# A change to a kernel

A Trainium2 kernel in raw Bass. Each change is traced through the code before it is run; then its result is given, and at the end why.

## The inputs

From the reference program:

~~~python
kernel_name = 'mk_xattn_seq_d1_seqx_r2_1ab7d9'
_drawn_inputs = setup_inputs
def setup_inputs(seed: int=0):
    np.random.seed(seed)
    _w = jnp.asarray
    def _rec_inputs():
        import jax
        import jax.numpy as jnp
        _rk = jax.random.key(seed)
        x = -0.000125 + 0.9999 * jax.random.normal(jax.random.fold_in(_rk, 1), (4, 1024, 1024), jnp.float32)
        _lenS = 1024 - jax.random.randint(jax.random.fold_in(_rk, 7), (4,), 0, max(1, 1024 // 4) + 1, jnp.int32)
        _lenS2 = 2048 - jax.random.randint(jax.random.fold_in(_rk, 8), (4,), 0, max(1, 2048 // 4) + 1, jnp.int32)
        _ctx_1024P = jax.random.normal(jax.random.fold_in(_rk, 11), (4, 16, 512), jnp.float32)
        _ctx_1024c = jax.random.dirichlet(jax.random.fold_in(_rk, 511), 0.3 * jnp.ones((16,), jnp.float32), (4, 2048))
        _ctx_1024t = jnp.einsum('bsk,bkd->bsd', _ctx_1024c, _ctx_1024P)
        _ctx_1024t = _ctx_1024t * jax.lax.rsqrt(jnp.mean(jnp.square(_ctx_1024t)) + 1e-12) * 0.953939
        ctx_1024 = 4.13588e-05 + 0.999923 * (_ctx_1024t + 0.3 * jax.random.normal(jax.random.fold_in(_rk, 611), (4, 2048, 512), jnp.float32))
        return (x, ctx_1024)
    x, ctx_1024 = _rec_inputs()
    def _L0_xattn_setup():
        import jax, jax.numpy as jnp
        import numpy as np
        EPS = 1e-06
        def _rmsnorm(x, w):
            var = jnp.mean(jnp.square(x), axis=-1, keepdims=True)
            return x * jax.lax.rsqrt(var + EPS) * w
        key = jax.random.key(seed)
        ks = jax.random.split(key, 6)
        B, N, M = (4, 2048, 1024)
        d_model, memory_dim = (1024, 512)
        hidden_states = jax.random.normal(ks[0], (B, N, d_model), dtype=jnp.float32)
        memory = jax.random.normal(ks[1], (B, M, memory_dim), dtype=jnp.float32)
        W_mem = jax.random.normal(ks[2], (d_model, memory_dim), dtype=jnp.float32) / np.sqrt(memory_dim)
        W_gate = jax.random.normal(ks[3], (d_model, 2 * d_model), dtype=jnp.float32) / np.sqrt(2 * d_model)
        b_gate = jax.random.normal(ks[4], (d_model,), dtype=jnp.float32) * 0.01
        norm_w = jnp.ones((d_model,), dtype=jnp.float32)
        return {'hidden_states': hidden_states, 'memory': memory, 'W_mem': W_mem, 'W_gate': W_gate, 'b_gate': b_gate, 'norm_w': norm_w}
    _L0_xattn_all = _L0_xattn_setup()
    _L0_xattn_in = {k: v for k, v in _L0_xattn_all.items() if k in ('W_mem', 'W_gate', 'b_gate', 'norm_w')}
    del _L0_xattn_all
    return {'x': x, 'ctx_1024': ctx_1024, 'L0_xattn_W_mem': _L0_xattn_in['W_mem'], 'L0_xattn_W_gate': _L0_xattn_in['W_gate'], 'L0_xattn_b_gate': _L0_xattn_in['b_gate'], 'L0_xattn_norm_w': _L0_xattn_in['norm_w']}
def setup_inputs(seed=0):
    import zlib
    import numpy as np
    out = dict(_drawn_inputs(seed))
    spreads = {'L0_xattn_norm_w': (1.0, 0.2)}
    factors = {'L0_xattn_b_gate': 50.71}
    for name, (base, spread) in spreads.items():
        noise = np.random.default_rng([zlib.crc32(name.encode()), seed]).standard_normal(out[name].shape)
        drawn = base * np.exp(spread * noise) if base else spread * noise
        out[name] = jnp.asarray(drawn.astype(out[name].dtype))
    for name, factor in factors.items():
        out[name] = (out[name] * factor).astype(out[name].dtype)
    return out
~~~

## The kernel

This version passes the check below. Parts that the changes do not touch are left out, as marked.

~~~python
from contextlib import ExitStack
import concourse.bass as bass
from concourse import mybir
ALU = mybir.AluOpType
ACT = mybir.ActivationFunctionType
AX_X = mybir.AxisListType.X
F32 = mybir.dt.float32
F32R = mybir.dt.float32r
P = 128
NQ = 4
SQ = 32
BANK = 512
HI, LO = 0, 1
PASSES = ((HI, HI), (HI, LO), (LO, HI))
RMS_EPS = 1e-6
def build(nc, x, mem, w_mem, w_gate, b_gate, norm_w, out):
    NB, N, D = x.shape
    _, M, C = mem.shape
    ROWS = NB * N
    NBLK = ROWS // BANK
    NUNIT = ROWS // P
    NPAIR = NUNIT // 2
    UPB = N // P
    DT = D // P
    CT = C // P
    MB = M // BANK
    TPB = BANK // P
    DH = D // BANK
    GB = D // BANK
    CHX = D // NQ
    CHC = C // NQ
    SCALE = float(D) ** -0.5
    assert C == BANK and M % BANK == 0 and MB == 4 and DT == 8 and UPB == 8 and DH == 2 and NBLK == 8
    x_rows = x.rearrange("b n d -> (b n) d")
    out_rows = out.rearrange("b n d -> (b n) d")
    q_dram = nc.dram_tensor("q_scratch", [NUNIT, P, CT * P], F32).ap()
    am_dram = nc.dram_tensor("am_scratch", [NUNIT, P, TPB * CHC], F32).ap()
    prob_dram = nc.dram_tensor("prob_scratch", [NUNIT, P, M], F32).ap()
    zx_dram = nc.dram_tensor("zx_scratch", [ROWS, D], F32).ap()
    wc_dram = nc.dram_tensor("wc_scratch", [P, CT, D], F32).ap()
    wm_dram = nc.dram_tensor("wm_scratch", [7, P, D], F32).ap()
    with ExitStack() as ctx:
        def sb(name, shape, dt):
            return ctx.enter_context(nc.sbuf_tensor(name, shape, dt))
        def sem(name):
            return ctx.enter_context(nc.semaphore(name))
        KW = 256
        R1 = sb("region_t", [P, 64 * KW], F32R)
        R2 = sb("region_n", [P, 64 * KW], F32R)
        R3 = sb("region_l", [P, 20 * KW], F32R)
        F = sb("region_f", [P, 48 * KW], F32)
        prob = sb("prob", [P, M], F32)
        am_out = sb("am_out", [P, C], F32)
        max_part = sb("max_part", [P, MB], F32)
        row_max = sb("row_max", [P, 1], F32)
        neg_max = sb("neg_max", [P, 1], F32)
        sum_part = sb("sum_part", [P, MB], F32)
        row_sum = sb("row_sum", [P, 1], F32)
        row_inv = sb("row_inv", [P, 1], F32)
        sq_mean = sb("sq_mean", [P, 2], F32)
        norm_eps = sb("norm_eps", [P, 1], F32)
        mean_sq = sb("mean_sq", [P, 2], F32)
        rstd = sb("rstd", [P, 2], F32)
        m_half = sb("minus_half", [P, 1], F32)
        f_tile = [F[:, 4 * KW * s:4 * KW * (s + 1)] for s in range(12)]
        f_half = [F[:, 2 * KW * s:2 * KW * (s + 1)] for s in range(24)]
        a_xt = R1[:, 32 * KW:64 * KW].rearrange("p (h t n) -> p h t n", h=2, t=DT)
        a_w = R2[:, 0:32 * KW].rearrange("p (h t c) -> p h t c", h=2, t=DT)
        a_in = F[:, 0:16 * KW]
        a_tf = F[:, 16 * KW:32 * KW]
        a_wf = F[:, 32 * KW:48 * KW].rearrange("p (t c) -> p t c", t=DT)
        a_ef = F[:, 32 * KW:48 * KW]
        a_wc = prob[:].rearrange("p (c n) -> p c n", c=CT)
        a_q = prob[:].rearrange("p (u c n) -> p u c n", u=TPB, c=CT)
        HT = DT // 2
        raw_b = R3[:, 0:16 * KW].rearrange("p (k n) -> p k n", k=2)
        ef_x, ef_y = a_ef[:, 0:8 * KW], a_ef[:, 8 * KW:16 * KW]
        def slot_of(region, lo):
            return region[:, lo * KW:(lo + 16) * KW].rearrange("p (h t n) -> p h t n", h=2, t=HT)
        w_b11, w_b21 = slot_of(R1, 0), slot_of(R1, 16)
        w_b22, w_t3 = slot_of(R2, 32), slot_of(R2, 48)
        w_t2 = a_w[:, :, 0:HT, :]
        w_t1, w_t4 = a_xt[:, :, 0:HT, :], a_xt[:, :, HT:DT, :]
        late = a_w[:, :, HT:DT, :]
        A11, A12, S2, S1, S3, A22, S4 = range(7)
        NPROD = 7
        z_w = (w_b11, w_b21, w_t2, w_t1, w_t3, w_t4, w_b22)
        z_x = [R3[:, 4 * KW * s:4 * KW * (s + 1)].rearrange("p (h t n) -> p h t n", h=2, t=HT) for s in range(5)]
        z_x += [late[:, :, s, :].rearrange("p h (t n) -> p h t n", t=HT) for s in range(2)]
        z_raw = f_tile[0:2]
        z_xt = f_tile[2:4]
# ... lines 92 to 96 left out
        z_s1, z_s2 = f_half[20], f_half[21]
        z_s3, z_s4 = prob[:, 0:BANK], prob[:, BANK:2 * BANK]
        z_bias = (am_out[:], f_half[22])
        b_mt = R1[:, :].rearrange("p (j h t m) -> p j h t m", j=MB, h=2, t=CT)
        b_mn = R2[:, :].rearrange("p (j h s c) -> p j h s c", j=MB, h=2, s=TPB)
        b_pt = R3[:, 0:16 * KW].rearrange("p (h k n) -> p h k n", h=2, k=MB * TPB)
        b_q = R3[:, 16 * KW:20 * KW].rearrange("p (h c n) -> p h c n", c=CT, h=2)
        b_q1 = R3[:, 12 * KW:16 * KW].rearrange("p (h c n) -> p h c n", c=CT, h=2)
        b_in = [F[:, 8 * KW * s:8 * KW * (s + 1)] for s in range(4)]
        b_tf = [f_tile[s] for s in (8, 9, 0, 1, 2, 3, 4, 5)]
        MN_SLOT = (3, 0, 1, 2)
        b_px = F[:, 40 * KW:48 * KW]
        q_f, q_first = am_out[:], (prob[:, 2 * BANK:3 * BANK], prob[:, 3 * BANK:4 * BANK])
        CH = CT // 2
        CB = CH * P
        NGROUP = 3
        def group_of(region, lo, blocks):
            return region[:, lo * KW:(lo + 2 * blocks) * KW].rearrange("p (h f) -> p h f", h=2)
        at_12 = [group_of(R3, 16, 2), group_of(R3, 2, 2)]
        at_s = [group_of(R1, 56, 4), group_of(R3, 6, 4)]
        at_22 = [group_of(R3, 0, 1), group_of(R3, 14, 1)]
        def at_operand(par, i):
            k = {A11: 0, A12: 1, S1: 0, S3: 1, S2: 2, S4: 3, A22: 0}[i]
            group = at_12 if i in (A11, A12) else at_22 if i == A22 else at_s
            return group[par][:, :, CB * k:CB * (k + 1)]
# ... lines 122 to 125 left out
        ORDER = (A11, S1, S2, A12, S3, S4, A22)
        def slot_w(region, n):
            return region[:, 8 * n * KW:8 * (n + 1) * KW].rearrange("p (h t n) -> p h t n", h=2, t=CH)
        c_w = [[slot_w(region, n) for n in range(NPROD)] for region in (R1, R2)]
        f_block = [F[:, (8 + 4 * k) * KW:(12 + 4 * k) * KW] for k in range(8)]
        f_wraw = F[:, 8 * KW:24 * KW]
        m_b11, m_b12, m_b21, m_b22 = f_block[4:8]
        m_t1, m_t3, m_t2, m_t4 = f_block[0:4]
        c_b11, c_t1, c_t2, c_b21, c_t3, c_b22, c_t4, c_b12 = f_block
        m_order = (m_b11, m_t1, m_t2, m_b21, m_t3, m_b22, m_t4)
        c_gate = [prob[:], F[:, 40 * KW:48 * KW]]
        c_u = [F[:, 8 * KW:16 * KW], F[:, 16 * KW:24 * KW]]
        c_nw = f_block[4]
        c_ain = f_block[7]
        c_xres = F[:, 28 * KW:36 * KW]
        c_square = R2[:, 56 * KW:60 * KW]
        def quad(tile, u, h):
            return tile[:, D * u + BANK * h:D * u + BANK * (h + 1)]
        def unit_tile(tile, u):
            return tile[:, D * u:D * (u + 1)]
        bank = [ctx.enter_context(nc.psum_tensor(f"bank{i}", [P, BANK], F32)) for i in range(7)]
        ps_t = bank[4:6]
        ps_am = bank[6]
        za, zb, zf, cb, ca, cf = bank[0:6]
        z_a, z_b, z_c, z_d = bank[0:4]
        const_ready = sem("const_ready")
        w_loaded, g0_loaded = [sem(f"w_loaded{h}") for h in range(3)], [sem(f"g0_loaded{h}") for h in range(3)]
        w_hi, w_ready, g0_tile_t = sem("w_hi"), sem("w_ready"), sem("g0_tile_t")
        x0_tile_hi, x0_tile_ready = sem("x0_tile_hi"), sem("x0_tile_ready")
        half_loaded, half_t = [sem(f"half_loaded{s}") for s in range(2)], sem("half_t")
        xt_hi, xt_ready = sem("xt_hi"), sem("xt_ready")
        q_half, q_done, q_ready = sem("q_half"), sem("q_done"), sem("q_ready")
        block_stored = sem("block_stored")
        raw_stored = [sem(f"raw_stored{k}") for k in range(2)]
        w7_sum, w7_hi, w7_ready = sem("w7_sum"), sem("w7_hi"), sem("w7_ready")
        zraw_loaded, bias_loaded = [sem(f"zraw_loaded{u}") for u in range(2)], [sem(f"bias_loaded{h}") for h in range(2)]
        zt_t, z_sum, z_hi, z_ready = sem("zt_t"), sem("z_sum"), sem("z_hi"), sem("z_ready")
        z_prod, z_ev = sem("z_prod"), sem("z_ev")
        zx_stored = [sem(f"zx_stored{i}") for i in range(3)]
        mt_loaded = [sem(f"mt_loaded{j}") for j in range(MB)]
        mn_loaded = [sem(f"mn_loaded{j}") for j in range(MB)]
        mt_t, mt_hi, mt_ready = sem("mt_t"), sem("mt_hi"), sem("mt_ready")
        mn_hi, mn_ready = sem("mn_hi"), sem("mn_ready")
        q_first_loaded = [sem(f"q_first_loaded{u}") for u in range(2)]
        uq_loaded, uq_hi, uq_ready = sem("uq_loaded"), sem("uq_hi"), sem("uq_ready")
        s_done, max_done, max_all, neg_ready = sem("s_done"), sem("max_done"), sem("max_all"), sem("neg_ready")
        exp_done, sum_done, inv_done = sem("exp_done"), sem("sum_done"), sem("inv_done")
# ... lines 173 to 188 left out
        HALVES = ("G1a", "G1b", "X0a", "X0b", "E0a", "X1a", "X1b", "E0b", "X2a", "X2b", "E1a", "X3a", "X3b", "E1b",
                  "X4a", "X4b", "X5a", "X5b", "X6a", "X6b", "X7a", "X7b")
        BLOCKS = ("G0", "G1", "X0", "X1", "X2", "X3", "X4", "X5", "X6", "X7")
        NBLOCKS = len(BLOCKS)
        LAST = NBLOCKS - 1
        def nth(name):
            return HALVES.index(name) + 1
        def load_quadrants(eng, dst, src, width, signal, part=(0, 1)):
            chunk = width // NQ
            lo, hi = chunk // part[1] * part[0], chunk // part[1] * (part[0] + 1)
            v = dst.rearrange("p (b f) -> p b f", f=chunk)
            for q in range(NQ):
                eng.dma_start(v[SQ * q:SQ * (q + 1), :, lo:hi],
                              src[:, chunk * q + lo:chunk * q + hi].rearrange("(b i) f -> i b f", i=SQ)
                              ).then_inc(signal, 16)
        def transpose_blocks(dst, src, tiles, part=(0, 1)):
            ts = slice(tiles // part[1] * part[0], tiles // part[1] * (part[0] + 1))
            return nc.vector.transpose(dst.rearrange("p (t b i) -> p t b i", t=tiles, i=SQ)[:, ts],
                                       src.rearrange("p (b t j) -> p t b j", t=tiles, j=SQ)[:, ts])
        def tile_count(own, halves, t):
            return (halves, t // HT + 1) if t % HT == HT - 1 else (own, t - t // HT + 1)
        def tile_of_tf(t):
            return a_tf[:, BANK * t:BANK * (t + 1)]
        LEAD = ((0, 2), (2, 4), (4, 8))
        def lead_of(t):
            return t // 2 if t < HT else 2
        def w_piece(lead, n):
            lo, hi = LEAD[lead]
            src = a_wf.rearrange("p t (q c j) -> p t c q j", q=NQ, j=SQ)
            if lead == 2:
                ts, c = slice(lo, hi), n
                return (src[:, ts, c], *(a_w[:, part, ts, P * c:P * (c + 1)].rearrange("p t (q j) -> p t q j", q=NQ)
                                         for part in (HI, LO)))
            t, cs = lo + n // 2, range(2 * (n % 2), 2 * (n % 2) + 2)
            return (src[:, t, cs[0]:cs[1] + 1],
                    *(a_w[:, part, t, P * cs[0]:P * (cs[1] + 1)].rearrange("p (c q j) -> p c q j", q=NQ, j=SQ)
                      for part in (HI, LO)))
        def w_count(t, c):
            return 2 * t + c // 2 + 1 if t < HT else 2 * HT + c + 1
        def quarter(v):
            return v.rearrange("p (t n) -> p t n", t=HT)
        HPJ = 2
        MTS = MB * HPJ
        MN_FIRST = 2
        MN_EARLY = 2
        def mt_half(part, h):
            w = BANK // HPJ
            return b_mt[:, h // HPJ, part, :, w * (h % HPJ):w * (h % HPJ + 1)]
        def tf_half(h, first=False):
            return (mt0_tf if first else b_tf)[h].rearrange("p (t m) -> p t m", t=CT)
        def minus_hi(dst, src, hi):
            return nc.vector.tensor_tensor(dst, src, hi.bitcast(F32), ALU.subtract)
        def q_tile(unit_tile):
            return unit_tile.rearrange("p h c n -> p h (c n)")
        FIRST = (A11, A12, S3, S2, S1, A22, S4)
# ... lines 244 to 246 left out
        NEV = 8
        W7 = {A11: 1, A12: 2, A22: 7, S4: 3, S3: 4, S2: 5, S1: 6}
        SUM = {S1: 1, S3: 2, S2: 3, S4: 4}
# ... lines 250 to 252 left out
        GATE = {(0, 0): 1, (1, 1): 2, (0, 1): 3, (1, 0): 4}
        NGEV = 6
        block = ctx.enter_context(nc.Block())
        @block.sync
        def _(sp):
# ... lines 258 to 280 left out
            def store_raw(k):
                sp.wait_ge(half_t, nth(("E0a", "E0b")[k]))
                sp.dma_start(raw_b[:, k].bitcast(F32), (ef_x, ef_y)[k]).then_inc(raw_stored[k], 16)
            def store_wc(k):
                sp.wait_ge(q_ready, CT * (k + 1))
                sp.dma_start(wc_dram[:, :, BANK * k:BANK * (k + 1)], a_wc).then_inc(block_stored, 16)
            def store_q(n):
                sp.wait_ge(q_ready, (n + (GB + 1)) * CT)
                sp.dma_start(q_dram[n * TPB:(n + 1) * TPB].rearrange("u p f -> p u f"),
                             a_q.rearrange("p u c n -> p u (c n)")).then_inc(block_stored, 16)
# ... lines 291 to 314 left out
            def load_zraw(pair, u):
                load_quadrants(sp, z_raw[u], x_rows[bass.ds((pair * 2 + u) * P, P), :], D, zraw_loaded[u])
            def load_bias(h):
                half = b_gate[BANK * h:BANK * (h + 1)].rearrange("(a d) -> a d", a=1)
                sp.dma_start(z_bias[h], half.to_broadcast([P, BANK])).then_inc(bias_loaded[h], 16)
# ... lines 320 to 331 left out
            store_q(7)
            def store_zx(pair, u, cols, count, signal):
                sp.wait_ge(z_ev, pair * NEV + count)
                sp.dma_start(zx_dram[bass.ds((pair * 2 + u) * P, P), cols], z_out[u][:, cols]
                             ).then_inc(signal, 16)
            def pair_sp(p, loads=True):
                store_zx(p, 0, slice(0, BANK), EV_C11, zx_stored[0])
                if loads:
                    sp.wait_ge(zt_t, p * 2 + 5)
                    load_zraw(p + 3, 0)
                store_zx(p, 1, slice(0, D), EV_C21, zx_stored[2])
                if loads:
                    sp.wait_ge(zt_t, p * 2 + 6)
                    load_zraw(p + 3, 1)
                store_zx(p, 0, slice(BANK, D), EV_C12, zx_stored[1])
# ... lines 347 to 350 left out
            def load_mt(b, j, dst=None):
                load_quadrants(sp, b_in[j] if dst is None else dst, mem[b, BANK * j:BANK * (j + 1), :], C, mt_loaded[j])
            def load_mn(b, j):
                v = b_in[MN_SLOT[j]].rearrange("p (s c) -> p s c", s=TPB)
                for q in range(NQ):
                    r = M // NQ * q + P * j
                    sp.dma_start(v[SQ * q:SQ * (q + 1)],
                                 mem[b, r:r + P, :].rearrange("(s i) c -> i s c", i=SQ)).then_inc(mn_loaded[j], 16)
# ... lines 359 to 363 left out
            def load_q(unit):
                sp.dma_start(q_f, q_dram[unit]).then_inc(uq_loaded, 16)
            def store_am(i):
                sp.wait_ge(am_ready, i + 1)
                v = am_dram[i].rearrange("(q i) (b c) -> b i q c", q=NQ, b=TPB)
                for b in range(TPB):
                    sp.dma_start(v[b], am_out[SQ * b:SQ * (b + 1), :].rearrange("i (q c) -> i q c", q=NQ)
                                 ).then_inc(am_stored, 16)
# ... lines 372 to 389 left out
            def mn_slot_free(b, j):
                if j == 0:
                    sp.wait_ge(mt_t, b * MTS + MTS)
                else:
                    sp.wait_ge(mt_ready, b * MTS + HPJ * (j + 1))
            def exchange(unit, first=False):
                def there(j):
                    sp.wait_ge(exp_done, unit * MB + j + 1)
                    cols = slice(BANK * j, BANK * (j + 1))
                    sp.dma_start(prob_dram[unit, :, cols], prob[:, cols]).then_inc(p_stored[j], 16)
                def back(j):
                    sp.wait_ge(p_stored[j], (unit + 1) * 16)
                    if j == 0 and not first:
                        sp.wait_ge(pt_t, unit * MB)
                    sp.dma_start(b_px[SQ * j:SQ * (j + 1)].rearrange("i (b m) -> i b m", b=TPB),
                                 prob_dram[unit, :, BANK * j:BANK * (j + 1)].rearrange("(b i) m -> i b m", i=SQ)
                                 ).then_inc(px_loaded, 16)
# ... lines 407 to 421 left out
            def load_q_after_next(i, first=False):
                if not first:
                    sp.wait_ge(am_stored, i * 64)
                sp.wait_ge(s_done, (i + 2) * MB)
                load_q(i + 2)
            def step_sp(i, unit_after_next=True, softmax=True, first=False):
                if unit_after_next:
                    load_q_after_next(i, first)
                if softmax:
                    exchange(i + 1)
                store_am(i)
            def load_next_mt(b, j):
                sp.wait_ge(mn_ready, (b + 1) * MB)
                load_mt(b + 1, j)
            def load_next_mn(b, j):
                mn_slot_free(b + 1, j)
                load_mn(b + 1, j)
# ... lines 439 to 457 left out
            LB = (NB - 1) * UPB
# ... lines 459 to 473 left out
            def load_am(p):
                sp.dma_start(c_ain.rearrange("p (u f) -> p u f", u=2),
                             am_dram[bass.ds(p * 2, 2)].rearrange("u p f -> p u f")).then_inc(ain_loaded, 32)
            def load_zx(p, par):
                sp.dma_start(c_gate[par].rearrange("p (u d) -> p u d", u=2),
                             zx_dram[bass.ds(p * (2 * P), 2 * P), :].rearrange("(u p) d -> p u d", u=2)
                             ).then_inc(zx_loaded[par], 16)
            def store_out(p, par, u):
                sp.wait_ge(out_ready, p * 2 + (u + 1))
                sp.dma_start(out_rows[bass.ds(p * (2 * P) + u * P, P), :], unit_tile(c_u[par], u)
                             ).then_inc(out_stored[par][u], 16)
# ... lines 485 to 499 left out
            def load_xres(p):
                sp.dma_start(c_xres.rearrange("p (u d) -> p u d", u=2),
                             x_rows[bass.ds(p * (2 * P), 2 * P), :].rearrange("(u p) d -> p u d", u=2)
                             ).then_inc(xres_loaded, 16)
            load_xres(0)
            sp.wait_ge(am_stored, 64 * NUNIT)
            def pair_out(p, par, ahead=True, stored=True, am_ahead=True):
                if ahead:
                    sp.wait_ge(gc_ev, p * NGEV)
                    load_zx(p + 1, 1 - par)
                sp.wait_ge(fused_done, p * 2)
                load_xres(p)
                if stored:
                    for u in range(2):
                        store_out(p - 2, par, u)
                if am_ahead:
                    sp.wait_ge(ca_t, p * 2 + 4)
                    load_am(p + 2)
            sp.wait_ge(ca_t, 4)
            load_am(2)
            pair_out(1, 1, stored=False)
            with sp.Fori(1, NPAIR // 2 - 1) as i:
                for par in range(2):
                    pair_out(i * 2 + par, par)
            pair_out(NPAIR - 2, 0, am_ahead=False)
            pair_out(NPAIR - 1, 1, ahead=False, am_ahead=False)
            for u in range(2):
                store_out(NPAIR - 2, 0, u)
            store_out(NPAIR - 1, 1, 0)
            for n, h in enumerate((1, 0)):
                sp.wait_ge(out_ready, NUNIT + n)
                sp.dma_start(out_rows[ROWS - P:ROWS, BANK * h:BANK * (h + 1)], quad(c_u[1], 1, h)
                             ).then_inc(out_stored[1][1], 16)
            for u in range(2):
                sp.wait_ge(out_stored[0][u], 16 * (NPAIR // 2))
                sp.wait_ge(out_stored[1][u], 16 * (NPAIR // 2 + u))
        @block.gpsimd
        def _(pool):
            nc.gpsimd.memset(m_half[:], -0.5).then_inc(const_ready, 1)
            nc.gpsimd.memset(norm_eps[:], RMS_EPS).then_inc(const_ready, 1)
            pool.wait_ge(const_ready, 2)
            def inverse_root(p, u, last=0):
                pool.wait_ge(sq_done, p * 2 + (u + 1 + last))
                nc.gpsimd.tensor_tensor(mean_sq[:, u:u + 1], sq_mean[:, u:u + 1], norm_eps[:], ALU.add
                                        ).then_inc(var_done, 1)
                pool.wait_ge(var_done, p * 2 + (u + 1))
                nc.gpsimd.tensor_tensor(rstd[:, u:u + 1], mean_sq[:, u:u + 1], m_half[:], ALU.pow
                                        ).then_inc(rstd_done, 1)
            def pair_pool(p, par):
                for u in range(2):
                    inverse_root(p, u)
            with pool.Fori(0, NPAIR // 2 - 1) as i:
                for par in range(2):
                    pair_pool(i * 2 + par, par)
            pair_pool(NPAIR - 2, 0)
            inverse_root(NPAIR - 1, 0)
            inverse_root(NPAIR - 1, 1, last=2)
        @block.scalar
        def _(act):
            def split_w(lead):
                act.wait_ge(w_loaded[lead], 16 * NQ)
                for n in range(CT):
                    src, hi, _ = w_piece(lead, n)
                    nc.scalar.copy(hi, src).then_inc(w_hi, 1)
            def split_half(half):
                n = DT // 2 * BANK
                nc.scalar.copy(a_xt[:, HI, DT // 2 * half:DT // 2 * (half + 1), :].rearrange("p t n -> p (t n)"),
                               a_tf[:, n * half:n * (half + 1)]).then_inc(xt_hi, 1)
            def evacuate(k, c):
                if c == 0 and k > 0:
                    act.wait_ge(block_stored, 16 * k)
                act.wait_ge(q_done, k * CT + c + 1)
                if k < GB:
                    nc.scalar.copy(a_wc[:, c], bank[c][:]).then_inc(q_ready, 1)
                else:
                    nc.scalar.copy(a_q[:, :, c, :], bank[c][:].rearrange("p (u n) -> p u n", u=TPB)
                                   ).then_inc(q_ready, 1)
            def w7_split(i, src):
                nc.scalar.copy(z_w[i][:, HI], quarter(src)).then_inc(w7_hi, 1)
            for t in range(DT):
                if t == LEAD[lead_of(t)][0]:
                    split_w(lead_of(t))
                act.wait_ge(g0_tile_t, t + 1)
                signal, _ = tile_count(x0_tile_hi, xt_hi, t)
                nc.scalar.copy(a_xt[:, HI, t, :], tile_of_tf(t)).then_inc(signal, 1)
            for k in range(LAST):
                following = BLOCKS[k + 1]
# ... lines 587 to 605 left out
            def z_split(q, i, free=True):
                if i in SUM:
                    act.wait_ge(z_sum, q * len(SUM) + SUM[i])
                else:
                    act.wait_ge(zt_t, q * 2 + (2 if i == A22 else 1))
                if free:
                    act.wait_ge(z_prod, q * NPROD + (i + 1 - NPROD))
                nc.scalar.copy(z_x[i][:, HI], quarter(z_f[i])).then_inc(z_hi, 1)
            act.wait_ge(w7_sum, 3)
            for i in FIRST[0:3]:
# ... lines 616 to 632 left out
            def mt_split(b, halves, first=False):
                for h in halves:
                    act.wait_ge(mt_t, b * MTS + h + 1)
                    nc.scalar.copy(mt_half(HI, h), tf_half(h, first)).then_inc(mt_hi, 1)
            def mn_split(b, j):
                act.wait_ge(mn_loaded[j], (b + 1) * (16 * NQ))
                nc.scalar.copy(b_mn[:, j, HI].rearrange("p s c -> p (s c)"), b_in[MN_SLOT[j]]).then_inc(mn_hi, 1)
            def q_split_first(u, dst):
                act.wait_ge(q_first_loaded[u], 16)
                nc.scalar.copy(q_tile(dst)[:, HI], q_first[u]).then_inc(uq_hi, 1)
            def q_split(unit):
                act.wait_ge(uq_loaded, unit * 16 - 16)
                nc.scalar.copy(q_tile(b_q)[:, HI], q_f).then_inc(uq_hi, 1)
            def exps(unit, stored=True):
                act.wait_ge(neg_ready, unit + 1)
                if stored:
                    for j in range(MB):
                        act.wait_ge(p_stored[j], unit * 16)
                for j in range(MB):
                    nc.scalar.activation(prob[:, BANK * j:BANK * (j + 1)], bank[j][:], ACT.Exp, bias=neg_max[:],
                                         scale=SCALE, accum_out=sum_part[:, j:j + 1]).then_inc(exp_done, 1)
            def wcm_split(g, ns):
                for n in ns:
                    if g == 0:
                        act.wait_ge(wc_sum, 4)
                        act.wait_ge(s_done, (NUNIT - 1) * MB + n // 2 + 1)
                    else:
                        act.wait_ge(wm_loaded[n], 16)
                        act.wait_ge(av_done, (NUNIT - 1) * MB + n // 2 + 1)
                    nc.scalar.copy(c_w[g][n][:, HI].rearrange("p t n -> p (t n)"), f_block[n]).then_inc(wcm_hi, 1)
            def split_at(par, group, src):
                nc.scalar.copy(group[par][:, HI], src).then_inc(ca_hi, 1)
            def step_act(i, mn_of=None, mt_of=None, mn_next=None, softmax=True, first=False, weights=False,
                         unit_after_next=True):
# ... lines 667 to 718 left out
            LB = (NB - 1) * UPB
# ... lines 720 to 722 left out
            def seed_z(p):
                act.wait_ge(gz_prod, p * NPROD + 1)
                nc.scalar.copy(zb[:], za[:]).then_inc(gz_seed, 1)
            def gate(p, par, u, h, ev):
                act.wait_ge(gz_ev, p * NGEV + ev)
                v = quad(c_gate[par], u, h)
                nc.scalar.activation(v, v, ACT.Sigmoid).then_inc(gate_done, 1)
            def copy_c(p, product, dst, ps):
                act.wait_ge(gc_prod, p * NPROD + product)
                nc.scalar.copy(dst, ps[:]).then_inc(gc_copy, 1)
            def square(p, par, u, wait=True):
                act.wait_ge(fused_done, p * 2 + (u + 1))
                if u or wait:
                    act.wait_ge(sq_done, p * 2 + u)
                nc.scalar.activation(c_square, unit_tile(c_u[par], u), ACT.Square, scale=float(D) ** -0.5,
                                     accum_out=sq_mean[:, u:u + 1]
                                     ).then_inc(sq_done, 1)
# ... lines 740 to 796 left out
        def _(dve):
            def split_w(lead):
                for n in range(CT):
                    dve.wait_ge(w_hi, lead * CT + n + 1)
                    src, hi, lo = w_piece(lead, n)
                    minus_hi(lo, src, hi).then_inc(w_ready, 1)
            def transpose_half(name, dst=a_tf):
                n, h = nth(name) - 1, "ab".index(name[2])
                dve.wait_ge(half_loaded[n % 2], (n // 2 + 1) * (16 * NQ))
                nc.vector.transpose(
                    dst.rearrange("p (t b i) -> p t b i", t=DT, i=SQ)[:, HT * h:HT * (h + 1)],
                    a_in.rearrange("p (b t j) -> p t b j", t=DT, j=SQ)[:, HT * (n % 2):HT * (n % 2 + 1)]
                    ).then_inc(half_t, 1)
            def split_half(count, half):
                dve.wait_ge(xt_hi, count)
                n = DT // 2 * BANK
                sl = slice(DT // 2 * half, DT // 2 * (half + 1))
                minus_hi(a_xt[:, LO, sl, :].rearrange("p t n -> p (t n)"), a_tf[:, n * half:n * (half + 1)],
                         a_xt[:, HI, sl, :].rearrange("p t n -> p (t n)")).then_inc(xt_ready, 1)
            def w7_split(i, src):
                dve.wait_ge(w7_hi, W7[i])
                minus_hi(z_w[i][:, LO], quarter(src), z_w[i][:, HI]).then_inc(w7_ready, 1)
            def raw(k):
                return raw_b[:, k].bitcast(F32)
            def z_transpose(q, u):
                dve.wait_ge(zraw_loaded[u], q * (16 * NQ) + 16 * NQ)
                transpose_blocks(z_xt[u], z_raw[u], DT).then_inc(zt_t, 1)
            def z_add(dst, a, b, op):
                nc.vector.tensor_tensor(z_f[dst], a, b, op).then_inc(z_sum, 1)
            def z_sums(q):
                dve.wait_ge(zt_t, q * 2 + 2)
                z_add(S1, z_a21, z_f[A22], ALU.add)
                z_add(S3, z_f[A11], z_a21, ALU.subtract)
                dve.wait_ge(z_sum, q * len(SUM) + SUM[S1])
                z_add(S2, z_f[S1], z_f[A11], ALU.subtract)
            def z_last_sum(q):
                dve.wait_ge(z_sum, q * len(SUM) + SUM[S2])
                z_add(S4, z_f[A12], z_f[S2], ALU.subtract)
            def z_split(q, i, at=None):
                dve.wait_ge(z_hi, q * NPROD + (i if at is None else at) + 1)
                minus_hi(z_x[i][:, LO], quarter(z_f[i]), z_x[i][:, HI]).then_inc(z_ready, 1)
            for lead in range(len(LEAD)):
                split_w(lead)
                dve.wait_ge(g0_loaded[lead], 16 * NQ)
                tiles = range(*LEAD[lead])
                def transpose_tile(t):
                    transpose_blocks(a_tf, a_in, DT, part=(t, DT)).then_inc(g0_tile_t, 1)
                transpose_tile(tiles[0])
                for t in tiles:
# ... lines 846 to 848 left out
                    signal, _ = tile_count(x0_tile_ready, xt_ready, t)
                    minus_hi(a_xt[:, LO, t, :], tile_of_tf(t), a_xt[:, HI, t, :]).then_inc(signal, 1)
            dve.wait_ge(xt_ready, 1)
            transpose_half("G1a")
# ... lines 853 to 894 left out
            def z_split_first(*ids):
                for i in ids:
                    z_split(0, i, FIRST.index(i))
# ... lines 898 to 909 left out
            def z_out_tile(u, h):
                return z_out[u][:, BANK * h:BANK * (h + 1)]
            def ev(p, product, dst, ps, other, own=0, stored=None):
                dve.wait_ge(z_prod, p * NPROD + product + 1)
                if own:
                    dve.wait_ge(z_ev, p * NEV + own)
                if stored is not None:
                    dve.wait_ge(zx_stored[stored], p * 16)
                nc.vector.tensor_tensor(dst, ps[:], other, ALU.add).then_inc(z_ev, 1)
            def pair_dve(p, following=True, after=True, stored=True, between=lambda i: None):
                def split(i):
                    if following:
                        z_split(p + 1, i)
                    between(i)
# ... lines 924 to 981 left out
            def second_sums(i):
                if i == 1:
                    dve.wait_ge(z_ready, 2 * NPROD)
                    z_sums(2)
                    z_last_sum(2)
                if i == 2:
                    dve.wait_ge(z_sum, 3 * len(SUM))
# ... lines 989 to 1004 left out
            def mt_split(b, h, first=False):
                dve.wait_ge(mt_hi, b * MTS + h + 1)
                minus_hi(mt_half(LO, h), tf_half(h, first), mt_half(HI, h)).then_inc(mt_ready, 1)
            def mn_split(b, j):
                dve.wait_ge(mn_hi, b * MB + j + 1)
                minus_hi(b_mn[:, j, LO].rearrange("p s c -> p (s c)"), b_in[MN_SLOT[j]],
                         b_mn[:, j, HI].rearrange("p s c -> p (s c)")).then_inc(mn_ready, 1)
            def q_split_first(u, dst):
                dve.wait_ge(uq_hi, u + 1)
                minus_hi(q_tile(dst)[:, LO], q_first[u], q_tile(dst)[:, HI]).then_inc(uq_ready, 1)
            def q_split(unit):
                dve.wait_ge(uq_hi, unit + 1)
                minus_hi(q_tile(b_q)[:, LO], q_f, q_tile(b_q)[:, HI]).then_inc(uq_ready, 1)
            def block_max(unit, j):
                dve.wait_ge(s_done, unit * MB + j + 1)
                nc.vector.reduce_max(max_part[:, j:j + 1], bank[j][:], AX_X).then_inc(max_done, 1)
            def unit_max(unit):
                dve.wait_ge(max_done, unit * MB + MB)
                nc.vector.reduce_max(row_max[:], max_part[:], AX_X).then_inc(max_all, 1)
                dve.wait_ge(max_all, unit + 1)
                nc.vector.tensor_scalar(neg_max[:], row_max[:], -SCALE, None, ALU.mult).then_inc(neg_ready, 1)
            def unit_sum(unit):
                dve.wait_ge(exp_done, unit * MB + MB)
                nc.vector.reduce_sum(row_sum[:], sum_part[:], AX_X).then_inc(sum_done, 1)
            def unit_inverse(unit):
                dve.wait_ge(sum_done, unit + 1)
                nc.vector.reciprocal(row_inv[:], row_sum[:]).then_inc(inv_done, 1)
            def normalise_am(i, split):
                dve.wait_ge(av_done, i * MB + MB)
                if split:
                    dve.wait_ge(uq_ready, i + 3)
                else:
                    dve.wait_ge(am_stored, i * 64)
                dve.wait_ge(inv_done, i + 1)
                nc.vector.tensor_scalar(am_out[:], ps_am[:], row_inv[:], None, ALU.mult).then_inc(am_ready, 1)
            def pt_transpose(i, g):
                if g >= 2:
                    dve.wait_ge(pt_ready, i * MB + g - 1)
                v = b_px.rearrange("p (b k j) -> p k b j", b=TPB, j=SQ)
                nc.vector.transpose(ps_t[g % 2][:].rearrange("p (k b i) -> p k b i", k=TPB, i=SQ),
                                    v[:, TPB * g:TPB * (g + 1)]).then_inc(pt_t, 1)
            def wcm_split(g, ns):
                for n in ns:
                    dve.wait_ge(wcm_hi, g * NPROD + n + 1)
                    w = c_w[g][n]
                    minus_hi(w[:, LO].rearrange("p t n -> p (t n)"), f_block[n],
                             w[:, HI].rearrange("p t n -> p (t n)")).then_inc(wcm_ready, 1)
            def block_op(dst, a, b, op, signal):
                nc.vector.tensor_tensor(dst, a, b, op).then_inc(signal, 1)
            def transpose_wm(kh, ch):
                src = f_wraw.rearrange("p (b t j) -> p t b j", t=CT, j=SQ)
                nb = BANK // SQ
                nc.vector.transpose(f_block[4 + 2 * kh + ch].rearrange("p (t b i) -> p t b i", t=CH, i=SQ),
                                    src[:, CH * kh:CH * (kh + 1), nb * ch:nb * (ch + 1)]).then_inc(wm_t, 1)
            def sums_of_weights(b11, b12, b21, b22, t1, t2, t3, t4, signal):
                block_op(t1, b12, b11, ALU.subtract, signal)
                block_op(t3, b22, b12, ALU.subtract, signal)
                dve.wait_ge(signal, 1)
                block_op(t2, b22, t1, ALU.subtract, signal)
                dve.wait_ge(signal, 3)
                block_op(t4, b21, t2, ALU.subtract, signal)
            def transpose_am(p, src):
                dve.wait_ge(ain_loaded, (p + 1) * 32)
                for u in range(2):
                    transpose_blocks(atf[:, C * u:C * (u + 1)], src[u], CT).then_inc(ca_t, 1)
            def sums_of_am(p):
                a11, a12, a21, a22, s1, s3, s2, s4 = atf_block
                dve.wait_ge(ca_t, p * 2 + 2)
                block_op(s1, a21, a22, ALU.add, ca_sum)
                block_op(s3, a11, a21, ALU.subtract, ca_sum)
                dve.wait_ge(ca_sum, p * 4 + 1)
                block_op(s2, s1, a11, ALU.subtract, ca_sum)
                dve.wait_ge(ca_sum, p * 4 + 3)
                block_op(s4, a12, s2, ALU.subtract, ca_sum)
            def split_at(p, n, par, group, src):
                dve.wait_ge(ca_hi, p * NGROUP + n)
                minus_hi(group[par][:, LO], src, group[par][:, HI]).then_inc(ca_ready, 1)
            c_ain_units = [c_ain[:, C * u:C * (u + 1)] for u in range(2)]
            def gate_part(p, par, product, ps, u, h, opened=0):
                dve.wait_ge(gz_prod, p * NPROD + product)
                if opened:
                    dve.wait_ge(gz_ev, p * NGEV + opened)
                v = quad(c_gate[par], u, h)
                nc.vector.tensor_tensor(v, ps[:], v, ALU.add).then_inc(gz_ev, 1)
            def context_part(p, par, product, copied, ps, u, h):
                dve.wait_ge(gc_prod, p * NPROD + product)
                dve.wait_ge(gc_copy, p * 3 + copied)
                v = quad(c_u[par], u, h)
                nc.vector.tensor_tensor(v, ps[:], v, ALU.add).then_inc(gc_ev, 1)
            def gated(p, par, u, h, src, product=0, opened=0):
                if product:
                    dve.wait_ge(gc_prod, p * NPROD + product)
                if opened:
                    dve.wait_ge(gc_ev, p * NGEV + opened)
                dve.wait_ge(gate_done, p * 4 + GATE[u, h])
                nc.vector.tensor_tensor(quad(c_u[par], u, h), src, quad(c_gate[par], u, h), ALU.mult
                                        ).then_inc(gc_ev, 1)
            def scale(p, par, u):
                dve.wait_ge(rstd_done, p * 2 + (u + 1))
                v = unit_tile(c_u[par], u)
                nc.vector.scalar_tensor_tensor(out=v, in0=v, scalar=rstd[:, u:u + 1], in1=c_nw, op0=ALU.mult,
                                               op1=ALU.mult).then_inc(out_ready, 1)
            def residual_unit(p, par, u):
                dve.wait_ge(xres_loaded, p * 16 + 16)
                dve.wait_ge(gc_ev, p * NGEV + (U12, U21)[u])
                v = unit_tile(c_u[par], u)
                nc.vector.tensor_tensor(v, v, unit_tile(c_xres, u), ALU.add).then_inc(fused_done, 1)
# ... lines 1112 to 1195 left out
            def block_first(i):
                if i == 2:
                    mt_transpose(0, 0, first=True)
                if i == 3:
                    mt_transpose(0, 1, first=True)
# ... lines 1201 to 1242 left out
            LB = (NB - 1) * UPB
# ... lines 1244 to 1253 left out
            def first_operands():
                dve.wait_ge(wc_loaded, 16 * 4)
                sums_of_weights(c_b11, c_b12, c_b21, c_b22, c_t1, c_t2, c_t3, c_t4, wc_sum)
                transpose_am(0, c_ain0)
                sums_of_am(0)
            step_dve(LB + 5, last=first_operands)
            step_dve(LB + 6, weights=True, unit_after_next=False)
            def first_gate():
                dve.wait_ge(zx_loaded[0], 16)
                gate_part(0, 0, 2, zf, 1, 1)
                gate_part(0, 0, 3, za, 0, 1)
                gate_part(0, 0, 4, zb, 0, 0)
                wcm_split(1, range(0, 4))
                split_at(0, 3, 0, at_22, atf_22)
# ... lines 1268 to 1288 left out
            LP = NPAIR - 1
            pair_c(LP - 1, 0, NPAIR // 2 - 1)
            pair_c(LP, 1, NPAIR // 2 - 1, following=False)
            def residual(u, h, count):
                v = quad(c_u[1], u, h)
                dve.wait_ge(gc_ev, LP * NGEV + count)
                nc.vector.tensor_tensor(v, v, quad(c_xres, u, h), ALU.add).then_inc(fused_done, 1)
            def last_square(h, count):
                v = quad(c_u[1], 1, h)
                dve.wait_ge(fused_done, 2 * LP + count)
                nc.vector.tensor_tensor_reduce(out=quad(c_gate[0], 1, h), in0=v, in1=v, scale=1.0 / D, scalar=0.0,
                                               op0=ALU.mult, op1=ALU.add, accum_out=sum_part[:, h:h + 1]
                                               ).then_inc(sq_done, 1)
# ... lines 1302 to 1317 left out
            for h in (1, 0):
                v = quad(c_u[1], 1, h)
                nc.vector.scalar_tensor_tensor(out=v, in0=v, scalar=rstd[:, 1:2], in1=c_nw[:, BANK * h:BANK * (h + 1)],
                                               op0=ALU.mult, op1=ALU.mult).then_inc(out_ready, 1)
        @block.tensor
        def _(pe):
            def product(dst, lhs, rhs, first, last):
                for n, (a, b) in enumerate(PASSES):
                    mm = nc.tensor.matmul(dst, lhs(a), rhs(b), start=first and n == 0,
                                          stop=last and n == len(PASSES) - 1)
                return mm
            def block_q0():
                for t in range(DT):
                    pe.wait_ge(*tile_count(x0_tile_ready, xt_ready, t))
                    for c in range(CT):
                        if t <= HT:
                            pe.wait_ge(w_ready, w_count(t, c))
                        mm = product(bank[c][:], lambda a: a_w[:, a, t, P * c:P * (c + 1)],
                                     lambda b: a_xt[:, b, t, :], t == 0, t == DT - 1)
                        if t == DT - 1:
                            mm.then_inc(q_done, 1)
                    if t == HT - 1:
                        mm.then_inc(q_half, 1)
            def block_q(k):
                for half in range(2):
                    pe.wait_ge(xt_ready, k * 2 + half + 1)
                    for c in range(CT):
                        if half == 0:
                            pe.wait_ge(q_ready, (k - 1) * CT + c + 1)
                        tiles = range(DT // 2 * half, DT // 2 * (half + 1))
                        for t in tiles:
                            mm = product(bank[c][:], lambda a: a_w[:, a, t, P * c:P * (c + 1)],
                                         lambda b: a_xt[:, b, t, :], t == 0, t == DT - 1)
                        if half == 1:
                            mm.then_inc(q_done, 1)
                    if half == 0:
                        mm.then_inc(q_half, 1)
            block_q0()
            with pe.Fori(1, NBLOCKS) as k:
                block_q(k)
            def z_product(p, i, ps, opens, closes, first):
                pe.wait_ge(z_ready, p * NPROD + (FIRST.index(i) if first else i) + 1)
                for t in range(HT):
                    for n, (a, b) in enumerate(PASSES):
                        mm = nc.tensor.matmul(ps[:], z_x[i][:, a, t, :], z_w[i][:, b, t, :],
                                              start=opens and t == 0 and n == 0,
                                              stop=closes and t == HT - 1 and n == len(PASSES) - 1,
                                              skip_group_check=True)
                mm.then_inc(z_prod, 1)
            def pair_pe(p, first=False):
                def free(c, before, count):
                    if first:
                        pe.wait_ge(q_ready, LAST * CT + c + 1)
                    else:
                        pe.wait_ge(z_ev, p * NEV + (count - NEV))
                def weights(i):
                    if first:
                        pe.wait_ge(w7_ready, W7[i])
                free(0, p, EV_S3)
# ... lines 1377 to 1399 left out
            def scores(unit, j, q=b_q):
                for t in range(CT):
                    mm = product(bank[j][:], lambda a: q[:, a, t, :], lambda b: b_mt[:, j, b, t, :],
                                 t == 0, t == CT - 1)
                mm.then_inc(s_done, 1)
            def step_pe(i, next_mt=None, own_mn=None, softmax=True, am_before=True, q=b_q):
                if softmax:
                    pe.wait_ge(uq_ready, i + 2)
                    for j in range(MB):
                        pe.wait_ge(exp_done, i * MB + j + 1)
                        if next_mt is not None:
                            pe.wait_ge(mt_ready, next_mt * MTS + HPJ * (j + 1))
                        scores(i + 1, j, q)
                if am_before:
                    pe.wait_ge(am_ready, i)
                for g in range(MB):
                    pe.wait_ge(pt_ready, i * MB + g + 1)
                    if own_mn is not None:
                        pe.wait_ge(mn_ready, own_mn * MB + g + 1)
                    for s in range(TPB):
                        m = TPB * g + s
                        mm = product(ps_am[:], lambda a: b_pt[:, a, m, :], lambda b: b_mn[:, g, b, s, :],
                                     m == 0, m == MB * TPB - 1)
                    mm.then_inc(av_done, 1)
            pe.wait_ge(uq_ready, 1)
            freed = (EV_S3, EV_C11, EV_C21, EV_C12)
            for j in range(MB):
                pe.wait_ge(z_ev, (NPAIR - 1) * NEV + freed[j])
                pe.wait_ge(mt_ready, HPJ * (j + 1))
                scores(0, j)
            step_pe(0, own_mn=0, am_before=False, q=b_q1)
            with pe.Fori(0, NB - 1) as b:
                with pe.Fori(1, 7) as u:
                    step_pe(b * UPB + u)
                step_pe(b * UPB + 7, next_mt=b + 1)
                step_pe(b * UPB + 8, own_mn=b + 1)
            LB = (NB - 1) * UPB
            with pe.Fori(1, 7) as u:
                step_pe(LB + u)
            def half_product(ps, par, w, n, opens, closes, signal):
                x = at_operand(par, ORDER[n])
                for t in range(CH):
                    for m, (a, b) in enumerate(PASSES):
                        mm = nc.tensor.matmul(ps[:], x[:, a, P * t:P * (t + 1)], w[n][:, b, t, :],
                                              start=opens and t == 0 and m == 0,
                                              stop=closes and t == CH - 1 and m == len(PASSES) - 1,
                                              skip_group_check=True)
                mm.then_inc(signal, 1)
            def gate_product(p, par, n, first=False):
                if first:
                    pe.wait_ge(wcm_ready, n)
                    if n == 1:
# ... lines 1452 to 1463 left out
            def context_product(p, par, n, first=False):
                if first:
                    pe.wait_ge(wcm_ready, NPROD + n)
                elif n == 1:
                    pe.wait_ge(gc_ev, p * NGEV)
                if n in (3, 5, 6):
                    pe.wait_ge(gc_copy, p * 3 + {3: COPY_B, 5: COPY_12, 6: COPY_22}[n])
                if n == 7:
                    pe.wait_ge(gc_ev, p * NGEV + U22_OPEN)
                ps = {1: ca, 2: cf, 3: ca, 4: cb, 5: ca, 6: cf, 7: ca}[n]
                half_product(ps, par, c_w[1], n - 1, n in (1, 2), n in (4, 6, 7), gc_prod)
            def pair_c(p, par, first=False):
                gate_product(p, par, 1)
                context_product(p - 1, 1 - par, 7, first=first)
                gate_product(p, par, 2)
                gate_product(p, par, 3)
                for n in range(1, 5):
                    context_product(p, par, n)
                    gate_product(p, par, n + 3)
                context_product(p, par, 5)
                context_product(p, par, 6)
# ... lines 1485 to 1498 left out
_INS = ["x", "ctx_1024", "L0_xattn_W_mem", "L0_xattn_W_gate", "L0_xattn_b_gate", "L0_xattn_norm_w"]
def kernel(**inputs):
# ... lines 1501 to 1506 left out
    for name in _INS:
        a = _np.ascontiguousarray(inputs[name])
        arrays[f"in_{name}"] = a
        args.append(nc.dram_tensor(f"in_{name}", a.shape, _mybir.dt.from_np(a.dtype), kind="ExternalInput").ap())
    shape = inputs["x"].shape
    out = nc.dram_tensor("out", shape, _mybir.dt.float32, kind="ExternalOutput").ap()
# ... lines 1513 to 1516 left out
~~~

## The check

Each version is built for the chip and then run in the instruction-level simulator with its race detector on. The run must end, and the outputs must be finite and agree with the reference within bounds. A version can fail by a data race, a semaphore race, a deadlock, NaN or inf, wrong values, a read of memory that it has not written, or a refusal by the build. The simulator fills memory that was never written with NaN and refuses most reads of bytes that still belong to an earlier tile.

## Change 1, to the kernel above

~~~diff
--- before.py
+++ after.py
@@ -67,6 +67,7 @@
         a_xt = R1[:, 32 * KW:64 * KW].rearrange("p (h t n) -> p h t n", h=2, t=DT)
         a_w = R2[:, 0:32 * KW].rearrange("p (h t c) -> p h t c", h=2, t=DT)
         a_in = F[:, 0:16 * KW]
+        idle_op = a_xt[:, LO, DT - 1, :]
         a_tf = F[:, 16 * KW:32 * KW]
         a_wf = F[:, 32 * KW:48 * KW].rearrange("p (t c) -> p t c", t=DT)
         a_ef = F[:, 32 * KW:48 * KW]
@@ -148,7 +149,7 @@
         ps_am = bank[6]
         za, zb, zf, cb, ca, cf = bank[0:6]
         z_a, z_b, z_c, z_d = bank[0:4]
-        const_ready = sem("const_ready")
+        const_ready, warm_ready = sem("const_ready"), sem("warm_ready")
         w_loaded, g0_loaded = [sem(f"w_loaded{h}") for h in range(3)], [sem(f"g0_loaded{h}") for h in range(3)]
         w_hi, w_ready, g0_tile_t = sem("w_hi"), sem("w_ready"), sem("g0_tile_t")
         x0_tile_hi, x0_tile_ready = sem("x0_tile_hi"), sem("x0_tile_ready")
@@ -535,6 +536,7 @@
                 sp.wait_ge(out_stored[1][u], 16 * (NPAIR // 2 + u))
         @block.gpsimd
         def _(pool):
+            nc.gpsimd.memset(prob[:, 0:BANK], 0.0).then_inc(warm_ready, 1)
             nc.gpsimd.memset(m_half[:], -0.5).then_inc(const_ready, 1)
             nc.gpsimd.memset(norm_eps[:], RMS_EPS).then_inc(const_ready, 1)
             pool.wait_ge(const_ready, 2)
@@ -556,6 +558,8 @@
             inverse_root(NPAIR - 1, 1, last=2)
         @block.scalar
         def _(act):
+            act.wait_ge(warm_ready, 1)
+            nc.scalar.copy(idle_op, prob[:, 0:BANK]).then_inc(warm_ready, 1)
             def split_w(lead):
                 act.wait_ge(w_loaded[lead], 16 * NQ)
                 for n in range(CT):
@@ -1352,6 +1356,11 @@
                             mm.then_inc(q_done, 1)
                     if half == 0:
                         mm.then_inc(q_half, 1)
+            def idle_products(lhs, rhs, count):
+                for _ in range(count):
+                    nc.tensor.matmul(ps_am[:], lhs, rhs, start=True, stop=True, skip_group_check=True)
+            pe.wait_ge(warm_ready, 2)
+            idle_products(idle_op[:, 0:P], idle_op, 24)
             block_q0()
             with pe.Fori(1, NBLOCKS) as k:
                 block_q(k)
@@ -1427,6 +1436,7 @@
                 pe.wait_ge(z_ev, (NPAIR - 1) * NEV + freed[j])
                 pe.wait_ge(mt_ready, HPJ * (j + 1))
                 scores(0, j)
+            idle_products(b_q1[:, HI, 0, :], b_mt[:, 0, HI, 0, :], 6)
             step_pe(0, own_mn=0, am_before=False, q=b_q1)
             with pe.Fori(0, NB - 1) as b:
                 with pe.Fori(1, 7) as u:
~~~

### Trace

1. The hunks, in order:
- `idle_op = a_xt[:, LO, DT - 1, :]`: a [128, 512] F32R view in R1, the LO half of x-tile 7.
- New semaphore `warm_ready`.
- gpsimd: memset of `prob[:, 0:BANK]`, `warm_ready` +1.
- scalar: wait 1, copy `prob[:, 0:BANK]` into `idle_op`, `warm_ready` +1.
- tensor: wait 2, then 24 matmuls reading `idle_op` into `ps_am` (bank 6), before `block_q0()`.
- tensor: after `scores(0, j)`, 6 matmuls reading `b_q1[:, HI, 0, :]` and `b_mt[:, 0, HI, 0, :]` into `ps_am`.

2. `warm_ready`. The memset takes it to 1; the copy waits for 1 and takes it to 2; PE waits for 2. The increments are chained and the semaphore is never cleared or reused. Neither a deadlock nor an ambiguous wait arises.

3. Legality. The memset writes F32 in SBUF. The copy converts F32 to an F32R output, as `split_half` also does. The matmul has a 128x128 stationary operand, a 128x512 moving operand and one 2 KiB bank as output. `idle_op` was written before it is read, and zeros give finite products. No SBUF space is added, and bank 6 already exists.

4. `prob[:, 0:512]`: who writes it next? `evacuate` writes `a_wc[:, c]` from ScalarE, behind the idle copy in the strict FIFO and after `q_done`. PE produces `q_done` only after waiting for `warm_ready` 2, so both the memset and the copy's read precede that write. This buffer is safe.

5. `idle_op`, write against write. DVE later writes it in the G0 loop: `minus_hi(a_xt[:, LO, t, :], tile_of_tf(t), a_xt[:, HI, t, :])` with t=7. DVE has earlier waited in `split_w(2)` for `w_hi` up to 12, incremented by ScalarE copies that come after the idle copy. The write by ScalarE is therefore ordered first.

6. `idle_op`, PE reads against that DVE write. What makes DVE wait until the 24 products have read? The DVE trips are:
- lead 0: `w_hi` 1..4, `g0_loaded[0]` 64, tiles 0, 1.
- lead 1: `w_hi` 5..8, `g0_loaded[1]` 64, tiles 2, 3.
- lead 2: `w_hi` 9..12, `g0_loaded[2]` 64, tiles 4..7.

ScalarE's side waits for `w_loaded`, `g0_tile_t` and, once, `warm_ready` 1. None of these is incremented by PE. The idle matmuls carry no `then_inc`; PE's first printed increment is `q_half`, after t=3 of `block_q0`. Three lines of the DVE loop (846 to 848) and the sync engine's load code are left out. Their printed neighbours leave room for the HI-copy wait and the next tile transpose. In the first block no consumer had to release `a_xt`, so the printed code gives no reason for a PE wait there.

7. Can the readiness signal close it indirectly? PE waits at t=7 for `xt_ready` 2, raised by that very DVE write. That orders the write before the real matmuls, the opposite direction from the one needed. Even if the 24 products would usually finish while the loads are still running, this is only timing. The read and the write of R1's tile-7 LO bytes have no printed ordering: a write-after-read race.

8. Bank 6 for the first burst. `ps_am` is next read by `normalise_am`, after `av_done` 4 from PE. PE writes stay in program order, and the real group begins with `start` at m=0, which clears the bits and overwrites. The idle sums do not leak into it.

9. The second burst: which unit does `b_q1` hold? `scores(0, j)` uses the default `b_q`; `step_pe(0, ..., q=b_q1)` scores unit 1 and first waits `pe.wait_ge(uq_ready, i + 2)`, that is 2. The burst stands before that wait. PE has waited only for `uq_ready` 1, the four `z_ev` counts and `mt_ready` 8. ScalarE's `q_split_first` writes HI of `b_q1` and is acknowledged through `uq_ready` 2. Whether `mt_ready` 8 covers it depends on the order of calls in left-out lines, so this one remains a possible second race. `b_mt[:, 0, HI, 0, :]` is covered by `mt_ready` 2.

10. `b_mt` block 0 is later reused for batch 1. PE's later `s_done` and `av_done` increments follow the burst in PE order, so waits on those also cover these reads.

11. Weighing. Values would probably stay right, because the idle products are discarded and zeros are finite. The fault met first is the unordered pair in step 6: 24 PE reads of `a_xt[:, LO, 7, :]` against DVE's G0 tile-7 write. The early `b_q1` read of step 9 comes later and is less certain. The forecast is a data race reported at the first burst's operand.

Verdict before the run: it fails with a data race (chance of passing: 14 in 100).

### Result

The version failed with a data race.

~~~text
RaceCondition: Single-core race (core 0)
WRITE(region_t) without proper synchronization with prior op READ(region_t) which is PE instruction #24, but this WRITE is only synchronized with PE instructions through #0.
Prior Instruction I-4397 :  PE Matmult out=[dt.float32@bank6_set:[[512, 128], [1, 512]]] in=[dt.float32r@region_t_set+15872:[[16384, 128], [1, 512]], dt.float32r@region_t_set+15872:[[16384, 128], [1, 128]]] start_tensor_calc=True stop_tensor_calc=True tile_size=(128, 128) tile_position=(0, 0) 
Current Instruction I-2500 : DVE TensorTensor wait:S[xt_hi]>=2 out=[dt.float32r@region_t_set+15872:[[16384, 128], [1, 512]]] in=[dt.float32@region_f_set+7680:[[12288, 128], [1, 512]], dt.float32@region_t_set+11776:[[16384, 128], [1, 512]]] op=AluOpType.subtract  update:S[xt_ready]++1
~~~

## Trying a fix

Step 6: I-2500 is DVE's tile-7 `minus_hi`, waiting only on `xt_hi`; I-4397, PE #24, is the last idle product reading `region_t_set+15872`. PE must signal that product before DVE writes. Step 9's early `b_q1` read likely needs `uq_ready` 2 before the second burst.

~~~diff
--- before.py
+++ after.py
@@ -851,4 +851,6 @@
                         transpose_tile(t + 1)
                     dve.wait_ge(*tile_count(x0_tile_hi, xt_hi, t))
+                    if t == DT - 1:
+                        dve.wait_ge(warm_ready, 3)
                     signal, _ = tile_count(x0_tile_ready, xt_ready, t)
                     minus_hi(a_xt[:, LO, t, :], tile_of_tf(t), a_xt[:, HI, t, :]).then_inc(signal, 1)
@@ -1359,7 +1361,8 @@
             def idle_products(lhs, rhs, count):
                 for _ in range(count):
-                    nc.tensor.matmul(ps_am[:], lhs, rhs, start=True, stop=True, skip_group_check=True)
+                    mm = nc.tensor.matmul(ps_am[:], lhs, rhs, start=True, stop=True, skip_group_check=True)
+                return mm
             pe.wait_ge(warm_ready, 2)
-            idle_products(idle_op[:, 0:P], idle_op, 24)
+            idle_products(idle_op[:, 0:P], idle_op, 24).then_inc(warm_ready, 1)
             block_q0()
             with pe.Fori(1, NBLOCKS) as k:
@@ -1437,4 +1440,5 @@
                 pe.wait_ge(mt_ready, HPJ * (j + 1))
                 scores(0, j)
+            pe.wait_ge(uq_ready, 2)
             idle_products(b_q1[:, HI, 0, :], b_mt[:, 0, HI, 0, :], 6)
             step_pe(0, own_mn=0, am_before=False, q=b_q1)
~~~

The 24th product raises `warm_ready` to 3 on completion, and DVE waits for 3 before the tile-7 write. PE reaches the burst without needing DVE, so no cycle forms. The `uq_ready` 2 wait stands directly before the same wait in `step_pe(0, ...)`, so it adds no deadlock. Later writers of `b_q1` must already follow `scores(1, j)`, which follows the burst. The remaining risk is a left-out use of `prob` or bank 6. Chance of passing: 90 in 100.

The patched version passed the check.

The run confirms that the patched version passes the check; it was not run on a chip. `warm_ready` 3 orders the tile-7 write after the burst and cures the race. The `b_q1` wait rests on left-out lines, was not tested alone and may be needless.

## Why change 1 failed

The rule is that a write must be ordered behind every earlier read of its bytes, and a read on another engine can be waited for only through something that engine raises. Before the change, tile 7's LO half had no earlier PE reader in the first block: PE's first reads of it follow the write through `xt_ready` 2.

On a chip (not run) the outputs should survive. The overlapping reads feed only `ps_am`, and the real group opens with `start` at m=0, which by the Trainium skill's PSUM page overwrites.

The trace in hindsight. The forecast of the trace was right, and step 6 decided it. It rested partly on the three left-out DVE loop lines and on the left-out loads; the message confirms the guess about the HI-copy wait. Step 7 rightly refused `xt_ready` 2 as protection.

The doubt in step 9 is not settled by these two runs. The first one stopped at the earlier race, and the patched version waits for `uq_ready` 2 before the second burst.

To carry over. When warm-up matmuls that signal nothing are put ahead of a kernel's first real work and borrow one of its operand buffers, check that the buffer's first real writer waits, directly or through other engines, on something PE raises after those reads; a first fill usually has no such wait, because it had no earlier reader.
